# A change to a kernel

A Trainium2 kernel in raw Bass. Each change is traced through the code before it is run; then its result is given, and at the end why.

## The inputs

The reference program's inputs, by name, type and shape:

~~~text
x: float32 [8, 512, 256]
cond_8: float32 [8, 8]
L0_cond_skill_gate: float32 [8, 256, 1024]
L0_cond_skill_up: float32 [8, 256, 1024]
L0_cond_skill_down: float32 [8, 1024, 256]
L0_cond_shared_gate: float32 [256, 1024]
L0_cond_shared_up: float32 [256, 1024]
L0_cond_shared_down: float32 [1024, 256]
L1_cond_W_base: float32 [256, 256]
L1_cond_b_base: float32 [256]
L1_cond_As: float32 [8, 16, 256]
L1_cond_Bs: float32 [8, 256, 16]
~~~

## The kernel

This version passes the check below. Parts that the changes do not touch are left out, as marked.

~~~python
from contextlib import ExitStack
import concourse.bass as bass
from concourse import mybir
ALU = mybir.AluOpType
ACT = mybir.ActivationFunctionType
AX_X = mybir.AxisListType.X
F32 = mybir.dt.float32
F32R = mybir.dt.float32r
U32 = mybir.dt.uint32
P = 128
TOP_K = 2
MOE_SCALE = 1.0 / 12
LORA_SCALE = 32.0 / 16
GATE, UP = 0, 1
# ... lines 15 to 19 left out
PRODUCTS = [(0, A11, B11, True), (2, S1, T1, True), (3, S3, T3, True), (1, S2, T2, True),
            (0, A12, B21, False), (2, S4, B22, False), (3, A22, T4, False)]
NP = len(PRODUCTS)
BANKS = [0, 2, 3, 1]
def cond_resid_kernel(nc, x, cond, skill_gate, skill_up, skill_down, shared_gate, shared_up,
                      shared_down, w_base, b_base, lora_a, lora_b, out):
    B, S, H = x.shape
    E, _, I = skill_gate.shape
    R = lora_a.shape[1]
    HC = H // P
    IC = I // P
    PAIRS = IC // 2
    PW = 2 * P
    TT = S // P
    K = TOP_K * IC
    Q = B // 2
# ... lines 36 to 53 stand in the diff
        def sb(name, shape, dt=F32):
            return ctx.enter_context(nc.sbuf_tensor(name, shape, dt))
        def psum(name):
            return ctx.enter_context(nc.psum_tensor(name, [P, 512], F32))
        def sem(name):
            return ctx.enter_context(nc.semaphore(name))
        wide = sb("wide", [P, PAIRS, 2 * 2 * NP * P], F32R)
        sh_dn = sb("sh_dn", [P, 2 * PAIRS * 2 * H], F32R)
        xc = [sb(f"xc{n}", [P, 2 * NP * S], F32R) for n in range(2)]
        inner_s = [sb(f"inner_{n}", [P, 4, S], F32R) for n in ("hi", "lo")]
        raw01 = sb("raw01", [P, 2, 6 * PW])
        xbuf = sb("xbuf", [P, 12 * PW])
        post = sb("post", [P, 11 * S])
# ... lines 67 to 69 left out
        w_eff = sb("w_eff", [P, HC * H])
# ... lines 71 to 94 left out
        xt_dram = nc.dram_tensor("xt_scratch", [B, P, HC * S], F32, kind="Internal").ap()
        sh_dram = nc.dram_tensor("sh_scratch", [B, P, HC * S], F32, kind="Internal").ap()
        rights_dram = nc.dram_tensor("rights_scratch", [B - 1, P, 2 * NP * HS], F32, kind="Internal").ap()
        LO = 2 * NP * P
        def left(j, hl, part, n):
            at = hl * LO + (part * NP + n) * P
# ... lines 101 to 104 left out
        def left_c(hl, part, c):
            at = hl * LO + (part * NP + S1 + 2 * c) * P
            return wide[:, 0, at:at + 2 * P]
        def shared_down_of(hl, j, p, m):
            at = ((hl * PAIRS + j) * 2 + p) * H + m * P
            return sh_dn[:, at:at + P]
        def shared_down_pair(hl, j):
            at = (hl * PAIRS + j) * 2 * H
            return sh_dn[:, at:at + 2 * H]
        def right(q, hl, n):
            at = (hl * NP + n) * S
            return xc[q % 2][:, at:at + S]
        def xt(r, c):
            at = (r * HC + c) * S
# ... lines 119 to 128 left out
        s_tmp = stage[:, 1, :].rearrange("p (g n c) -> p g n c", g=2, n=4)
# ... lines 130 to 132 left out
        raw = [raw01[:, 0, :], raw01[:, 1, :], xbuf[:, 0:6 * PW], xbuf[:, 6 * PW:12 * PW]]
        def raw_gu(slot):
            return raw[slot][:, 0:4 * PW]
        def raw_dn(slot):
            return raw[slot][:, 4 * PW:6 * PW]
        def raw4(j):
            return raw[j % 2][:, 0:4 * PW].rearrange("p (g n c) -> p g n c", g=2, n=4)
# ... lines 140 to 156 stand in the diff
                return xc[0][:, 4096 + hl * 1024:4096 + (hl + 1) * 1024]
# ... lines 158 to 169 stand in the diff
            if n in (T1, T2, T3, T4):
                return sums_x(par, hl)[:, (n - T1) * HS:(n - T1 + 1) * HS]
            at = {B11: 0, B21: S, B22: S + HS}[n]
            return x_cur(par, hl)[:, at:at + HS]
        def x_cur(par, hl):
            return xc[0][:, par * 2048 + hl * 1024:par * 2048 + (hl + 1) * 1024]
        sums_1 = [x_cur(1, n) for n in range(2)]
        a_s = [xc[1][:, n * H:(n + 1) * H] for n in range(2)]
        bw_s = [xc[1][:, 512 + n * H:512 + (n + 1) * H] for n in range(2)]
        w_eff_s = [xc[1][:, 1024 + n * 512:1024 + (n + 1) * 512] for n in range(2)]
# ... lines 180 to 183 left out
        xf = post[:, 9 * S:11 * S]
# ... lines 185 to 200 left out
        raw_landed = [sem(f"raw_landed{j}") for j in range(PAIRS)]
# ... lines 202 to 208 left out
        xf_landed = sem("xf_landed")
        base_landed = sem("base_landed")
# ... lines 211 to 214 left out
        product_done = sem("product_done")
# ... lines 216 to 219 left out
        down_done = sem("down_done")
# ... lines 221 to 235 left out
        weights_hi = sem("weights_hi")
# ... lines 237 to 240 left out
        w_eff_hi = sem("w_eff_hi")
# ... lines 242 to 248 left out
        sh_inner_ready = sem("sh_inner_ready")
# ... lines 250 to 256 left out
        weights_ready = sem("weights_ready")
        x_ready = sem("x_ready")
# ... lines 259 to 265 left out
        w_eff_done = sem("w_eff_done")
        w_eff_ready = sem("w_eff_ready")
        o_ready = sem("o_ready")
        o_t_done = sem("o_t_done")
        ex_product = sem("ex_product")
        ex_copied = sem("ex_copied")
        ex_v_done = sem("ex_v_done")
        ex_u1_done = sem("ex_u1_done")
        ex_c_done = sem("ex_c_done")
        ex_c22_done = sem("ex_c22_done")
        ex_gelu = sem("ex_gelu")
        ex_mul = sem("ex_mul")
# ... lines 278 to 283 stand in the diff
        ex_t_ready = sem("ex_t_ready")
        ident_zero = sem("ident_zero")
# ... lines 286 to 291 left out
        base_ready = sem("base_ready")
# ... lines 293 to 305 left out
        def products(u, part, n):
            return 8 * PAIRS + NP * matrix_no(u, part) + n + 1
        def rights(q, n):
            return 4 if q == 0 else 4 + NP * (q - 1) + n
# ... lines 310 to 328 stand in the diff
            sg = shared_gate.rearrange("(c p) i -> p c i", p=P)
            su = shared_up.rearrange("(c p) i -> p c i", p=P)
            sd = shared_down.rearrange("(j c p) h -> j p c h", p=P, c=2)
            def load_gate_up(j):
                cols = slice(j * PW, (j + 1) * PW)
                sp.dma_start(raw_part(j % 2, GATE), sg[:, :, cols]).then_inc(sh_landed[j], 16)
                sp.dma_start(raw_part(j % 2, UP), su[:, :, cols]).then_inc(sh_landed[j], 16)
            def load_down(j):
                sp.dma_start(raw_dn(j % 2).rearrange("p (c h) -> p c h", c=2), sd[j]).then_inc(dn_landed[j], 16)
            def load_routed(b, s, pairs):
                e = sp.value_load(top_e[0:1, b, s:s + 1], min_val=0, max_val=E - 1)
                gate = sk_gate[bass.ds(e, 1)].rearrange("e p c i -> (e p) c i")
                up = sk_up[bass.ds(e, 1)].rearrange("e p c i -> (e p) c i")
                down = sk_down[bass.ds(e, 1)].rearrange("e j p c h -> (e j) p c h")
                for j in pairs:
                    if s > 0:
                        sp.wait_ge(weights_ready, b * (TOP_K * PAIRS) + j + 1)
                    else:
                        sp.wait_ge(weights_ready, b * (TOP_K * PAIRS) - PAIRS + j + 1)
# ... lines 348 to 356 stand in the diff
                    for g in range(4):
# ... lines 358 to 360 left out
            def store_xt(qn, r):
# ... lines 362 to 365 left out
                sp.dma_start(xt_dram[2 * qn + r], xbuf[:, r * 2 * S:(r + 1) * 2 * S]).then_inc(xt_stored[r], 16)
# ... lines 367 to 463 left out
            sp.dma_start(xf_first, xt_dram[1]).then_inc(x0_landed, 16)
            sp.wait_ge(ex_t_made, 2)
            fill_slot(3, gate0, up0, down0)
            sp.wait_ge(ex_t_ready, 2)
# ... lines 468 to 470 left out
            load_routed(0, 1, range(0, 2))
            def store_blocks(b):
                rows = out[b].rearrange("(a r t) h -> r t a h", r=32, t=TT)
                for m in range(HC):
                    sp.wait_ge(o_ready, b * 2 + m + 1)
                    for g in range(4):
                        h0 = m * P + 32 * g
                        sp.dma_start(rows[:, :, :, h0:h0 + 32],
                                     o_blk[32 * g:32 * (g + 1), m, :].rearrange("r (t a h) -> r t a h", t=TT, h=32))\
# ... lines 480 to 486 stand in the diff
                    sp.wait_ge(sh_stored, 16 * (B - 2))
# ... lines 488 to 490 left out
                    sp.dma_start(xf, xt_dram[b]).then_inc(xf_landed, 16)
# ... lines 492 to 501 left out
                    sp.wait_ge(sums_stored, 16)
# ... lines 503 to 523 stand in the diff
                row(i * 2 + 1, 1, False, False)
# ... lines 525 to 531 left out
        def _(pool):
# ... lines 533 to 571 left out
            for u in range(NU):
# ... lines 573 to 592 left out
                if q > 0:
                    c22(u, UP)
# ... lines 595 to 599 left out
                if u < PAIRS - 1:
                    pool.wait_ge(sh_landed[u + 1], 32)
# ... lines 602 to 613 stand in the diff
                G.tensor_tensor(s1, a21, a22, ALU.add).then_inc(ex_s1_made, 1)
                G.tensor_tensor(s3, a11, a21, ALU.subtract)
                pool.wait_ge(ex_s1_made, 2 * st + 1)
                G.tensor_tensor(s2, s1, a11, ALU.subtract).then_inc(ex_s1_made, 1)
                pool.wait_ge(ex_s1_made, 2 * st + 2)
                G.tensor_tensor(s4, a12, s2, ALU.subtract).then_inc(ex_s_made, 1)
            def ex_c22(b, n_s):
                st = seven_no(b, n_s)
                pool.wait_ge(ex_v_done, st + 1)
                pool.wait_ge(ex_u1_done, st + 1)
                for part in (GATE, UP):
                    half = slice(part * HS, (part + 1) * HS)
# ... lines 626 to 631 stand in the diff
                    done = G.tensor_tensor(base[:, part], base[:, part], xf[:, part], ALU.add)
# ... lines 633 to 654 stand in the diff
            row(B - 1, False, True)
        @block.tensor
        def _(pe):
# ... lines 658 to 663 left out
            def output(j, part, t, bank):
# ... lines 665 to 667 left out
                last.then_inc(product_done, 1)
# ... lines 669 to 770 left out
            for u in range(1, NU):
# ... lines 772 to 776 left out
                else:
                    matrix(u, GATE)
                    shared_down_part(u - 1, 0)
                    matrix(u, UP)
                    shared_down_part(u - 1, 1)
            def project(par, k, dst, part):
                j, p = k % IC // 2, k % 2
                for c in range(HC):
                    last = product(dst[:], [ex_gu(hl, j, part, c, p) for hl in range(2)],
                                   [x_cur(par, hl)[:, c * S:(c + 1) * S] for hl in range(2)],
                                   c == 0, c == HC - 1)
                return last
# ... lines 789 to 799 stand in the diff
                    elif n == 3:
                        pe.wait_ge(gelu_done, whole(b, k, first))
                    elif n in (4, 5):
                        pe.wait_ge(ex_copied, 2 * st + n - 3)
                    else:
# ... lines 805 to 811 stand in the diff
            def down_chunk(k, first):
                return 1 - k % 2 if k // 2 in sevens_of(first) else k % 2
            def down(b, k, first):
                j, p = k % IC // 2, down_chunk(k, first)
                pe.wait_ge(inner_ready, b * K + k + 1)
                for m in range(HC):
                    last = product(ps_acc[m][:], [ex_dn(hl, j, p, m) for hl in range(2)],
                                   [v[:, k % 4, :] for v in inner_s], k == 0, k == K - 1)
                    if k == K - 1 and m < HC - 1:
                        last.then_inc(sum_done, 1)
                last.then_inc(down_done, 1)
# ... lines 823 to 884 left out
            def row(b, par, first, steps=range(K)):
                for k in steps:
# ... lines 887 to 901 left out
                    st = seventh(b, k, first)
# ... lines 903 to 951 left out
        def _(act):
            def take_hi(dst, src):
                return nc.scalar.copy(dst, src)
# ... lines 955 to 959 left out
            def split_sums(j):
                act.wait_ge(s_made, j + 1)
                act.wait_ge(product_done, 8 * (j + 1))
                take_hi(lefts(j, 0, slice(0, 2), S2, S1 + 1), s_tmp).then_inc(left_hi, 1)
# ... lines 964 to 970 left out
            def split_right(qn, n, src):
                if qn > 0 and n == B11:
                    if qn > 1:
                        act.wait_ge(product_done, products(PAIRS * (qn - 1) - 1, UP, NP - 1)
# ... lines 975 to 977 left out
                if qn > 0 and n in (B11, B21, B22):
                    act.wait_ge(xt_in, 4 * (qn - 1) + (3 if n == B11 else 4))
                    take_hi(both(right(qn, 0, n)), src).then_inc(right_hi, 1)
                else:
                    take_hi(right(qn, 0, n), src).then_inc(right_hi, 1)
# ... lines 983 to 995 stand in the diff
            act.wait_ge(ident_ready, 1)
            gelu_of(table[:], ident[:, 0:1])
            def inner_part(u, t):
# ... lines 999 to 1001 left out
                take_hi(inner_s[0][:, t, :], i_t[t]).then_inc(sh_inner_hi, 1)
            def gelu_block(u, t, bank):
                act.wait_ge(product_done, blocks(u, GATE, t))
# ... lines 1005 to 1007 left out
            def copy_out(u, part):
                m = matrix_no(u, part)
                for n, to, bank in ((0, u1, 0), (1, v57, 2)):
                    act.wait_ge(product_done, products(u, part, n))
# ... lines 1012 to 1126 left out
                        .then_inc(o_t_done, 1)
            def layer1_hi(b):
# ... lines 1129 to 1145 stand in the diff
                    if n == 0:
                        act.wait_ge(ex_mul, 3 * st)
                    nc.scalar.copy(to, ring[bank][:]).then_inc(ex_copied, 1)
            def ex_gelu_of(b, k, n_s, first):
                st = seven_no(b, n_s)
                act.wait_ge(ex_product, st * NP + 5)
                act.wait_ge(mul_done, whole(b, k, first))
                gelu_of(gelu[0][:, 0:HS], ring[0][:, 0:HS]).then_inc(ex_gelu, 1)
                act.wait_ge(ex_c_done, 2 * st + 1)
                gelu_of(gelu[0][:, HS:S], ex_c12[:, 0:HS]).then_inc(ex_gelu, 1)
                act.wait_ge(ex_c_done, 2 * st + 2)
                act.wait_ge(ex_c22_done, st + 1)
                gelu_of(gelu[1].rearrange("p (t n) -> p t n", t=2), ex_c2[:, :, 0:HS]).then_inc(ex_gelu, 1)
            def ex_inner_hi(b, k, n_s):
                st = seven_no(b, n_s)
                for i in range(2):
                    act.wait_ge(ex_mul, 3 * st + 2 + i)
                    act.wait_ge(down_done, b * K + k + i - 3)
                    take_hi(inner_s[0][:, k % 4 + i, :], inner[i]).then_inc(inner_hi, 1)
            def row(b, par, first, last):
# ... lines 1166 to 1187 stand in the diff
                    act.wait_ge(gate_done, whole(b, k, first) + 1)
                    if k < 2 and first:
                        act.wait_ge(sh_mul, 4 * (NU - 1) + k + 1)
                    elif k // 2 - 1 in sevens_of(first) or k < 2:
                        act.wait_ge(ex_mul, 3 * seventh(b, k, first))
                    else:
# ... lines 1194 to 1205 stand in the diff
                        if not first:
                            act.wait_ge(fold_done, b)
                        nc.scalar.activation(bw_s[0], b_t[:], ACT.Identity, scale=coef_now[:, par, TOP_K:TOP_K + 1])\
                            .then_inc(bw_hi, 1)
                    act.wait_ge(mul_done, whole(b, k, first) + 1)
                    if k >= 4 or not first:
                        act.wait_ge(down_done, b * K + k - 3)
                    else:
                        act.wait_ge(sh_down_done, 2 * NU - 1 + k // 2)
                    take_hi(inner_s[0][:, k % 4, :], inner[k % 2]).then_inc(inner_hi, 1)
# ... lines 1216 to 1223 stand in the diff
                    if first and k == CONST_STEP:
                        act.wait_ge(layer1_landed, 6 * 16)
# ... lines 1226 to 1238 stand in the diff
                row(i * 2 + 1, 1, False, False)
                row(i * 2 + 2, 0, False, False)
            row(B - 1, 1, False, True)
            for n, (c, cols) in enumerate(LAST_PARTS):
                act.wait_ge(x1_done, (B - 1) * 2 + n + 1)
                take_hi(x1_s[0][:, c, cols], x1[:, c * S:(c + 1) * S][:, cols]).then_inc(x1_hi, 1)
        @block.vector
        def _(dve):
            V = nc.vector
            def take_lo(dst, src, hi):
                return V.tensor_tensor(dst, src, hi.bitcast(F32), ALU.subtract)
# ... lines 1250 to 1253 left out
            def split_sums(j):
                dve.wait_ge(left_hi, LEFT_SUMS[j])
                take_lo(lefts(j, 1, slice(0, 2), S2, S1 + 1), s_tmp, lefts(j, 0, slice(0, 2), S2, S1 + 1))\
                    .then_inc(left_ready, 1)
            def split_shared_down(j):
                dve.wait_ge(sh_dn_hi, j + 1)
                take_lo(shared_down_pair(1, j), raw_dn(j % 2), shared_down_pair(0, j)).then_inc(sh_dn_ready, 1)
            def split_right(qn, n, src, done):
                dve.wait_ge(right_hi, done)
                if qn > 0 and n in (B11, B21, B22):
                    take_lo(both(right(qn, 1, n)), src, both(right(qn, 0, n))).then_inc(right_ready, 1)
                else:
                    take_lo(right(qn, 1, n), src, right(qn, 0, n)).then_inc(right_ready, 1)
            def turn_x(qn, r):
                dve.wait_ge(x_landed[r], 16 + 128 * qn)
                if qn > 1:
                    dve.wait_ge(right_hi, rights(qn - 1, NP))
                    dve.wait_ge(right_ready, rights(qn - 1, NP))
                dve.wait_ge(xt_stored[r], 16 * qn)
                blk = x_blk1 if qn == 1 and r == 1 else x_blk
                for c in range(HC):
                    V.transpose(xt(r, c), blk[:, c, :]).then_inc(xt_in, 1)
# ... lines 1276 to 1286 stand in the diff
                if u > 0:
                    dve.wait_ge(sh_inner_hi, 4 * (u - 1) + t + 1)
                V.tensor_tensor(i_t[t], g_t[t], ring[bank][:], ALU.mult).then_inc(sh_mul, 1)
            def sums(u, part):
                m = matrix_no(u, part)
                dve.wait_ge(product_done, products(u, part, 2))
                dve.wait_ge(copied, 2 * m + 2)
                V.tensor_tensor(v57, ring[3][:], v57, ALU.add).then_inc(v_done, 1)
                dve.wait_ge(product_done, products(u, part, 3))
                V.tensor_tensor(u1, ring[1][:], u1, ALU.add).then_inc(u1_done, 1)
            def off_diagonals(u, part):
                m = matrix_no(u, part)
                dve.wait_ge(u1_done, m + 1)
                for n in range(2):
                    to = (g_t if part == GATE else i_t)[1 + n]
                    dve.wait_ge(product_done, products(u, part, 5 + n))
# ... lines 1303 to 1463 left out
            def layer1_sum(b):
                dve.wait_ge(base_ready, b + 1)
                for m in range(HC):
                    if m < HC - 1:
                        dve.wait_ge(sum_done, b + 1)
                    else:
                        dve.wait_ge(down_done, b * K + K)
                    V.tensor_tensor(x1[:, m * S:(m + 1) * S], ps_acc[m][:], base[:, m * S:(m + 1) * S],
                                    ALU.add).then_inc(x1_done, 1)
            def layer1_lo(b):
                dve.wait_ge(x1_hi, b * 2 + 2)
                take_lo(x1_s[1], x1.rearrange("p (c s) -> p c s", c=HC), x1_s[0]).then_inc(x1_ready, 1)
            def turn_output(b):
# ... lines 1477 to 1485 stand in the diff
            def ex_seven(b, par, k, n_s):
                st = seven_no(b, n_s)
                s = k // IC
                dve.wait_ge(ex_product, st * NP + 3)
                dve.wait_ge(ex_copied, 2 * st + 2)
                V.tensor_tensor(ex_v, ring[3][:], ex_v, ALU.add).then_inc(ex_v_done, 1)
                dve.wait_ge(ex_product, st * NP + 4)
                V.tensor_tensor(ex_u1, ring[1][:], ex_u1, ALU.add).then_inc(ex_u1_done, 1)
                dve.wait_ge(ex_gelu, 3 * st + 1)
                dve.wait_ge(inner_ready, b * K + k)
                ex_inner(par, s, inner[0][:, 0:HS], gelu[0][:, 0:HS], ring[0][:, HS:S])
                dve.wait_ge(ex_product, st * NP + 6)
                dve.wait_ge(ex_u1_done, st + 1)
                V.tensor_tensor(ex_c12, ring[2][:], ex_u1, ALU.add).then_inc(ex_c_done, 1)
                dve.wait_ge(ex_product, st * NP + 7)
                V.tensor_tensor(ex_c21, ring[3][:], ex_u1, ALU.add).then_inc(ex_c_done, 1)
                dve.wait_ge(ex_gelu, 3 * st + 2)
                dve.wait_ge(ex_c_done, 2 * st + 1)
                ex_inner(par, s, inner[0][:, HS:S], gelu[0][:, HS:S], ex_c12[:, HS:S])
                dve.wait_ge(ex_gelu, 3 * st + 3)
                dve.wait_ge(ex_c_done, 2 * st + 2)
                dve.wait_ge(ex_mul, 3 * st + 2)
                ex_inner(par, s, inner[1].rearrange("p (t n) -> p t n", t=2),
                         gelu[1].rearrange("p (t n) -> p t n", t=2), ex_c2[:, :, HS:S])
                for i in range(2):
                    dve.wait_ge(inner_hi, b * K + k + i + 1)
                    take_lo(inner_s[1][:, k % 4 + i, :], inner[i], inner_s[0][:, k % 4 + i, :])                        .then_inc(inner_ready, 1)
            def row(b, par, first, last):
                split_at = SPLIT_FIRST if first else SPLIT_LATER
                sums_at = SUMS_FIRST if first else SUMS_LATER
                def split_pair(pr):
                    if pr < 2 * PAIRS:
# ... lines 1518 to 1527 stand in the diff
                    take_lo(x_cur(1 - par, 1)[:, cols], xf[:, cols], x_cur(1 - par, 0)[:, cols]).then_inc(x_ready, 1)
                for k in range(K):
                    s = k // IC
# ... lines 1531 to 1542 stand in the diff
                    if k % 2 == 0 and (k // 2 - 1 in sevens_of(first) or (k == 0 and not first)):
                        dve.wait_ge(inner_ready, b * K + k)
# ... lines 1545 to 1551 left out
                    V.scalar_tensor_tensor(out=inner[k % 2], in0=gelu[k % 2], scalar=coef_now[:, par, s:s + 1],
                                           in1=ring[2 + k % 2][:], op0=ALU.mult, op1=ALU.mult)\
                        .then_inc(mul_done, 1)
                    if k == L1_STEP + 1 and not first:
                        turn_output(b - 1)
# ... lines 1557 to 1563 stand in the diff
                        dve.wait_ge(bw_hi, b + 1)
                        V.scalar_tensor_tensor(out=bw_s[1], in0=b_t[:], scalar=coef_now[:, par, TOP_K:TOP_K + 1],
                                               in1=bw_s[0].bitcast(F32), op0=ALU.mult, op1=ALU.subtract)\
                            .then_inc(bw_ready, 1)
                    dve.wait_ge(inner_hi, b * K + k + 1)
                    take_lo(inner_s[1][:, k % 4, :], inner[k % 2], inner_s[0][:, k % 4, :])\
# ... lines 1570 to 1589 stand in the diff
                take_lo(x1_s[1][:, c, cols], x1[:, c * S:(c + 1) * S][:, cols], x1_s[0][:, c, cols])\
# ... lines 1591 to 1596 left out
            dve.wait_ge(base_ready, B)
            for c in range(HC):
                if c == 0:
                    dve.wait_ge(sum_done, B)
                else:
                    dve.wait_ge(down_done, B * K)
                for half in range(2):
                    cols = LAST_PARTS[2 * c + half][1]
# ... lines 1605 to 1634 left out
~~~

## The check

Each version is built for the chip and then run in the instruction-level simulator with its race detector on. The run must end, and the outputs must be finite and agree with the reference within bounds. A version can fail by a data race, a semaphore race, a deadlock, NaN or inf, wrong values, a read of memory that it has not written, or a refusal by the build. The simulator fills memory that was never written with NaN and refuses most reads of bytes that still belong to an earlier tile. The race detector takes semaphore waits and drains, with what follows from them, as order. Queue order serves between TensorE's matmuls and transposes, except in the row-tile case below; on another engine it does not order a compute instruction's write after an earlier compute instruction's read, whatever the distance. It also counts as data races, when nothing orders them, two engines on one PSUM bank and 32-partition quadrant, reads included; two matmuls from different row tiles of one tiling mode into one bank and quadrant; and two Pool instructions in which different Q7 cores both read or both write the same 16 partitions, the cores being counted from each operand's start partition. A wait on an engine's compute instruction covers its earlier compute instructions. Most reads of SBUF or PSUM bytes last written under another tensor's name are refused, padding included.

## Change 1, to the kernel above

~~~diff
--- before.py
+++ after.py
@@ -36,18 +36,20 @@
     NU = Q * PAIRS
     assert HC == 2 and TT == 4 and E * R == P and H == 256 and S == 512 and E == 8
     assert PAIRS == 4 and Q == 4
-    L1_STEP = 4
+    L1_STEP = 6
     CONST_STEP = 3
     BW_STEP = 5
     COEF_STEP = 13
-    FOLD_STEP = 8
-    W_EFF_STEP = 9
-    W_EFF_FIRST_STEP = 10
-    W_EFF_LO_STEP = 12
-    X_STEP = 8
+    FOLD_STEP = 12
+    W_EFF_STEP = 13
+    W_EFF_LO_STEP = 14
+    X_STEP = 12
+    X_FIRST_STEP = 6
+    X1_LO_STEP = 4
     TURN_STEP = 4
-    SEVEN = [1, 3, 5, 7]
-    FIRST_SEVEN = SEVEN[1:]
+    SEVEN = [1, 2, 4, 5, 7]
+    FIRST_SEVEN = SEVEN[2:]
+    WHOLE_FIRST = len(SEVEN) - len(FIRST_SEVEN)
     NS = len(SEVEN)
     HS = S // 2
     with ExitStack() as ctx:
@@ -140,17 +142,24 @@
         def raw_part(slot, part):
             return raw[slot][:, part * 2 * PW:(part + 1) * 2 * PW].rearrange("p (c i) -> p c i", c=HC)
         EX = 6 * PW
+        GROUP = 3 * PW
+        def groups(v):
+            return v.rearrange("p (g n) -> p g n", g=2)
+        def routed_part(slot, part):
+            return groups(raw[slot])[:, part, 0:2 * PW].rearrange("p (c i) -> p c i", c=HC)
         def ex_all(hl, j):
             return wide[:, j, hl * EX:(hl + 1) * EX]
-        def ex_gu_all(hl, j):
-            return wide[:, j, hl * EX:hl * EX + 4 * PW]
-        def ex_dn_all(hl, j):
-            return wide[:, j, hl * EX + 4 * PW:(hl + 1) * EX]
+        def gu_of(v):
+            return groups(v)[:, :, 0:2 * PW]
+        def dn_of(v):
+            return groups(v)[:, :, 2 * PW:GROUP]
+        def but_a21(v):
+            return groups(v)[:, :, P:GROUP]
         def ex_gu(hl, j, part, c, p):
-            at = hl * EX + (part * HC + c) * PW + p * P
+            at = hl * EX + part * GROUP + c * PW + p * P
             return wide[:, j, at:at + P]
         def ex_dn(hl, j, p, m):
-            at = hl * EX + 4 * PW + p * H + m * P
+            at = hl * EX + p * GROUP + 2 * PW + m * P
             return wide[:, j, at:at + P]
         def sums_x(par, hl):
             if par == 0:
@@ -158,12 +167,12 @@
             return sh_dn[:, 2048 + hl * 1024:2048 + (hl + 1) * 1024]
         def sums_x_all(par):
             return xc[0][:, 4096:6144] if par == 0 else sh_dn[:, 2048:4096]
-        def sums_w(n_s, hl):
-            at = 2048 + n_s % 2 * 2048 + hl * 1024
+        def sums_w(par, n_s, hl):
+            at = 2048 + (par + n_s) % 2 * 2048 + hl * 1024
             return xc[1][:, at:at + 1024].rearrange("p (g n c) -> p g n c", g=2, n=4)
-        def ex_left(n_s, hl, part, n):
+        def ex_left(par, n_s, hl, part, n):
             if n in (S1, S2, S3, S4):
-                return sums_w(n_s, hl)[:, part, n, :]
+                return sums_w(par, n_s, hl)[:, part, n, :]
             c, p = {A11: (0, 1), A12: (1, 1), A22: (1, 0)}[n]
             return ex_gu(hl, SEVEN[n_s] % PAIRS, part, c, p)
         def ex_right(par, hl, n):
@@ -278,6 +287,7 @@
         ex_s1_made = sem("ex_s1_made")
         ex_s_made = sem("ex_s_made")
         ex_s_hi = sem("ex_s_hi")
+        ex_s_split = sem("ex_s_split")
         ex_t1_made = sem("ex_t1_made")
         ex_t_made = sem("ex_t_made")
         ex_t_hi = sem("ex_t_hi")
@@ -310,19 +320,19 @@
         LEFT_BLOCKS = [3, 4, 6, 8]
         LEFT_SUMS = [5, 7, 9, 10]
         LAST_PARTS = [(c, slice(h * S // 2, (h + 1) * S // 2)) for c in range(2) for h in range(2)]
-        SPLIT_FIRST = {0: 2, 2: 3, 5: 4, 6: 5, 9: 6, 10: 7, 13: 8, 14: 9}
-        SPLIT_LATER = {1: 2, 4: 3, 6: 5, 9: 6, 10: 7, 13: 8, 14: 9}
-        SUMS_FIRST = {4: 1, 8: 2, 12: 3}
-        SUMS_LATER = {0: 0, 8: 2, 12: 3}
+        SPLIT_FIRST = {0: 2, 2: 3, 5: 4, 7: 5, 8: 6, 10: 7, 12: 8, 14: 9}
+        SPLIT_LATER = {1: 2, 2: 3, 6: 4, 7: 5, 8: 6, 10: 7, 12: 8, 14: 9}
+        SUMS_FIRST = {4: 2, 7: 3, 10: 4, 13: 5}
+        SUMS_LATER = {1: 1, 4: 2, 7: 3, 10: 4, 13: 5}
         def sevens_of(first):
             return FIRST_SEVEN if first else SEVEN
         def seventh(b, k, first):
-            return sum(2 * pr < k for pr in sevens_of(first)) + (0 if first else b * NS - 1)
+            return sum(2 * pr < k for pr in sevens_of(first)) + (0 if first else b * NS - WHOLE_FIRST)
         def whole(b, k, first):
             now = k - 2 * sum(2 * pr < k for pr in sevens_of(first))
-            return now if first else b * (K - 2 * NS) + 2 + now
+            return now if first else b * (K - 2 * NS) + 2 * WHOLE_FIRST + now
         def seven_no(b, n_s):
-            return b * NS + n_s - 1
+            return b * NS + n_s - WHOLE_FIRST
         block = ctx.enter_context(nc.Block())
         @block.sync
         def _(sp):
@@ -348,9 +358,9 @@
                     fill_slot(j, gate, up, down)
             def fill_slot(j, gate, up, down):
                 cols = slice(j * PW, (j + 1) * PW)
-                sp.dma_start(raw_part(j, GATE), gate[:, :, cols]).then_inc(raw_landed[j], 16)
-                sp.dma_start(raw_part(j, UP), up[:, :, cols]).then_inc(raw_landed[j], 16)
-                sp.dma_start(raw_dn(j).rearrange("p (c h) -> p c h", c=2), down[j]).then_inc(raw_landed[j], 16)
+                sp.dma_start(routed_part(j, GATE), gate[:, :, cols]).then_inc(raw_landed[j], 16)
+                sp.dma_start(routed_part(j, UP), up[:, :, cols]).then_inc(raw_landed[j], 16)
+                sp.dma_start(dn_of(raw[j]), down[j]).then_inc(raw_landed[j], 16)
             def load_x_blocks(b, blk):
                 rows = x[b].rearrange("(a r t) h -> r t a h", r=32, t=TT)
                 for c in range(HC):
@@ -480,7 +490,7 @@
                             .then_inc(out_landed, 16)
             def row(b, par, first, last):
                 if not first and not last:
-                    sp.wait_ge(ex_product, (b * NS - 1) * NP)
+                    sp.wait_ge(ex_product, (b * NS - WHOLE_FIRST) * NP)
                     load_rights(b, par)
                 if first:
                     sp.wait_ge(sh_mul, 4 * NU)
@@ -503,21 +513,28 @@
                     sp.wait_ge(sh_down_done, 2 * NU)
                     sp.dma_start(sums_x_all(1).bitcast(F32).rearrange("p (l n t) -> p l n t", l=2, n=4), sums_place)\
                         .then_inc(rights_landed, 16)
+                    tokens(b)
+                    load_routed(b, 1, range(2, PAIRS))
+                    load_routed(b + 1, 0, range(0, 2))
                 else:
+                    load_routed(b, 1, range(2, 3))
                     sp.wait_ge(x1_ready, b)
                     sp.wait_ge(sh_stored, 16 * B)
                     sp.dma_start(base, sh_dram[b]).then_inc(base_landed, 16)
-                load_routed(b, 1, range(2, PAIRS))
+                    load_routed(b, 1, range(3, 4))
+                    if not last:
+                        load_routed(b + 1, 0, range(0, 1))
+                    store_blocks(b - 1)
+                    if not last:
+                        load_routed(b + 1, 0, range(1, 2))
+                        tokens(b)
                 if not last:
-                    sp.wait_ge(base_ready, b + 1)
-                    sp.wait_ge(x_ready, b + 1)
-                    sp.dma_start(xf, xt_dram[b + 1]).then_inc(xf_landed, 16)
-                    load_routed(b + 1, 0, range(0, 1))
-                if not first:
-                    store_blocks(b - 1)
-                if not last:
-                    load_routed(b + 1, 0, range(1, PAIRS))
+                    load_routed(b + 1, 0, range(2, PAIRS))
                     load_routed(b + 1, 1, range(0, 2))
+            def tokens(b):
+                sp.wait_ge(base_ready, b + 1)
+                sp.wait_ge(x_ready, b + 1)
+                sp.dma_start(xf, xt_dram[b + 1]).then_inc(xf_landed, 16)
             row(0, 0, True, False)
             sp.wait_ge(rights_stored, 32 * (Q - 1))
             with sp.Fori(0, (B - 2) // 2) as i:
@@ -602,12 +619,13 @@
                     pool.wait_ge(left_hi, LEFT_SUMS[u])
                     pool.wait_ge(left_ready, LEFT_SUMS[u])
                     left_sums(u + 1)
-            def sums_of_weights(b, n_s):
+            def sums_of_weights(b, n_s, b_first=False):
                 s_, j = divmod(SEVEN[n_s], PAIRS)
                 st = seven_no(b, n_s)
                 pool.wait_ge(raw_landed[j], b * (48 * TOP_K) + 48 * (s_ + 1))
-                pool.wait_ge(weights_ready, b * (TOP_K * PAIRS) + (SEVEN[n_s - 1] + 1 if n_s else 0))
-                v = raw_gu(j).rearrange("p (g c i) -> p g c i", g=2, c=HC)
+                if not (b_first and SEVEN[n_s] == FIRST_SEVEN[0]):
+                    pool.wait_ge(ex_s_split, st)
+                v = gu_of(raw[j]).rearrange("p g (c i) -> p g c i", c=HC)
                 a11, a12 = v[:, :, 0, P:PW], v[:, :, 1, P:PW]
                 a21, a22 = v[:, :, 0, 0:P], v[:, :, 1, 0:P]
                 s1, s2, s3, s4 = (s_tmp[:, :, n, :] for n in (S1, S2, S3, S4))
@@ -626,6 +644,7 @@
                     last = G.tensor_tensor(ex_v[:, half], ex_v[:, half], ex_u1[:, half], ALU.add)
                 last.then_inc(ex_c22_done, 1)
             def row_sum(b):
+                pool.wait_ge(xf_landed, b * 16 + 16)
                 pool.wait_ge(base_landed, b * 16 + 16)
                 for n in range(4):
                     part = slice(n * HS, (n + 1) * HS)
@@ -633,22 +652,23 @@
                 done.then_inc(base_ready, 1)
             def row(b, first, last):
                 if first:
+                    row_sum(b)
                     pool.wait_ge(sh_stored, 16 * B)
-                    sums_of_weights(b, 1)
-                    row_sum(b)
-                    ex_c22(b, 1)
-                    sums_of_weights(b, 2)
+                    sums_of_weights(b, 2, True)
                 else:
-                    sums_of_weights(b, 1)
                     ex_c22(b, 0)
-                    row_sum(b)
                     sums_of_weights(b, 2)
                     ex_c22(b, 1)
                 sums_of_weights(b, 3)
+                sums_of_weights(b, 4)
                 ex_c22(b, 2)
+                if not first:
+                    row_sum(b)
+                ex_c22(b, 3)
                 if not last:
                     sums_of_weights(b + 1, 0)
-                ex_c22(b, 3)
+                    sums_of_weights(b + 1, 1)
+                ex_c22(b, 4)
             row(0, True, False)
             with pool.Fori(1, B - 1) as i:
                 row(i, False, False)
@@ -789,11 +809,13 @@
             def seven_products(b, par, k, n_s, first):
                 st = seven_no(b, n_s)
                 for n, (bank, a_, b_, opens) in enumerate(PRODUCTS):
-                    if n == 0:
+                    if n == 1 and first:
+                        pe.wait_ge(ex_t_ready, 1)
+                    if n < 4 and k // 2 - 1 in sevens_of(first):
+                        pe.wait_ge([ex_mul, ex_c_done, ex_c_done, ex_u1_done][n], [3 * st - 2, 2 * st - 1, 2 * st, st][n])
+                    elif n == 0:
                         pe.wait_ge(gelu_done, whole(b, k - 1, first))
                     elif n == 1:
-                        if first:
-                            pe.wait_ge(ex_t_ready, 1)
                         pe.wait_ge(mul_done, whole(b, k - 1, first))
                     elif n == 2:
                         pe.wait_ge(mul_done, whole(b, k, first))
@@ -805,7 +827,7 @@
                         pe.wait_ge(ex_v_done, st + 1)
                     for part in (GATE, UP):
                         last = product(ring[bank][:, part * HS:(part + 1) * HS],
-                                       [ex_left(n_s, hl, part, a_) for hl in range(2)],
+                                       [ex_left(par, n_s, hl, part, a_) for hl in range(2)],
                                        [ex_right(par, hl, b_) for hl in range(2)],
                                        opens and part == GATE, True, True)
                     last.then_inc(ex_product, 1)
@@ -983,13 +1005,16 @@
             def split_routed_gu(b, s, j, freed, count):
                 act.wait_ge(raw_landed[j], b * (48 * TOP_K) + 48 * (s + 1))
                 act.wait_ge(freed, count)
-                take_hi(ex_gu_all(0, j), raw_gu(j))
+                take_hi(gu_of(ex_all(0, j)), gu_of(raw[j]))
             def split_routed_dn(j):
-                take_hi(ex_dn_all(0, j), raw_dn(j)).then_inc(weights_hi, 1)
-            def split_routed(b, s, j, freed, count):
+                take_hi(dn_of(ex_all(0, j)), dn_of(raw[j])).then_inc(weights_hi, 1)
+            def split_routed(b, s, j, seven, freed, count):
                 act.wait_ge(raw_landed[j], b * (48 * TOP_K) + 48 * (s + 1))
                 act.wait_ge(freed, count)
-                take_hi(ex_all(0, j), raw[j]).then_inc(weights_hi, 1)
+                if seven:
+                    take_hi(but_a21(ex_all(0, j)), but_a21(raw[j])).then_inc(weights_hi, 1)
+                else:
+                    take_hi(ex_all(0, j), raw[j]).then_inc(weights_hi, 1)
             def split_sums_x(to, b):
                 act.wait_ge(ex_t_made, b + 1)
                 take_hi(to[0], t_tmp).then_inc(ex_t_hi, 1)
@@ -1129,17 +1154,18 @@
                 for c in range(HC):
                     act.wait_ge(x1_done, b * 2 + c + 1)
                     take_hi(x1_s[0][:, c, :], x1[:, c * S:(c + 1) * S]).then_inc(x1_hi, 1)
-            def split_sums_w(b, n_s):
+            def split_sums_w(b, par, n_s, b_first):
                 st = seven_no(b, n_s)
                 act.wait_ge(ex_s_made, st + 1)
-                act.wait_ge(ex_product, st * NP)
-                take_hi(sums_w(n_s, 0), s_tmp).then_inc(ex_s_hi, 1)
+                if not b_first or SEVEN[n_s] > FIRST_SEVEN[1]:
+                    act.wait_ge(ex_product, (st - 1) * NP)
+                take_hi(sums_w(par, n_s, 0), s_tmp).then_inc(ex_s_hi, 1)
             def ex_copy_out(b, n_s, first):
                 st = seven_no(b, n_s)
                 if first and SEVEN[n_s] == FIRST_SEVEN[0]:
                     act.wait_ge(turned_w, 1)
                     act.wait_ge(a_ready, 1)
-                elif n_s == 1:
+                elif SEVEN[n_s] == L1_STEP // 2 + 1:
                     act.wait_ge(o_ready, b * 2)
                 for n, to, bank in ((0, ex_u1, 0), (1, ex_v, 2)):
                     act.wait_ge(ex_product, st * NP + n + 1)
@@ -1166,22 +1192,35 @@
                 split_at = SPLIT_FIRST if first else SPLIT_LATER
                 sums_at = SUMS_FIRST if first else SUMS_LATER
                 def split_pair(pr):
+                    seven = pr % (2 * PAIRS) in sevens_of(first and pr < 2 * PAIRS)
                     if pr >= 2 * PAIRS:
                         if not last:
-                            split_routed(b + 1, 0, pr - 2 * PAIRS, down_done, b * K + 2 * pr - 6)
+                            split_routed(b + 1, 0, pr - 2 * PAIRS, seven, down_done, b * K + 2 * pr - 6)
                     elif pr >= PAIRS:
-                        split_routed(b, 1, pr - PAIRS, down_done, b * K + 2 * pr - 6)
+                        split_routed(b, 1, pr - PAIRS, seven, down_done, b * K + 2 * pr - 6)
                     elif first:
-                        split_routed(b, 0, pr, product_done, products(NU - PAIRS + pr, UP, NP - 1))
+                        split_routed(b, 0, pr, seven, product_done, products(NU - PAIRS + pr, UP, NP - 1))
                     else:
-                        split_routed(b, 0, pr, down_done, b * K + 2 * pr - 6)
+                        split_routed(b, 0, pr, seven, down_done, b * K + 2 * pr - 6)
+                def split_sums(n_s):
+                    if n_s < NS:
+                        split_sums_w(b, par, n_s, first)
+                    elif not last:
+                        split_sums_w(b + 1, 1 - par, n_s - NS, False)
+                def fold_hi():
+                    act.wait_ge(w_eff_done, b + 1)
+                    take_hi(w_eff_s[0], w_eff[:]).then_inc(w_eff_hi, 1)
                 for k in range(K):
                     if k // 2 in sevens_of(first):
                         if k % 2 == 0:
                             n_s = SEVEN.index(k // 2)
                             ex_copy_out(b, n_s, first)
+                            if k in sums_at:
+                                split_sums(sums_at[k])
                             if k in split_at:
                                 split_pair(split_at[k])
+                            if k == W_EFF_LO_STEP:
+                                fold_hi()
                             ex_gelu_of(b, k, n_s, first)
                             ex_inner_hi(b, k, n_s)
                         continue
@@ -1194,12 +1233,9 @@
                         act.wait_ge(mul_done, whole(b, k - 1, first))
                     gelu_of(gelu[k % 2], ring[k % 2][:]).then_inc(gelu_done, 1)
                     if k in sums_at:
-                        split_sums_w(b, sums_at[k])
+                        split_sums(sums_at[k])
                     if k in split_at:
                         split_pair(split_at[k])
-                    if k == W_EFF_LO_STEP:
-                        act.wait_ge(w_eff_done, b + 1)
-                        take_hi(w_eff_s[0], w_eff[:]).then_inc(w_eff_hi, 1)
                     if k == (BW_STEP if first else 0):
                         act.wait_ge(b_t_done, 1)
                         act.wait_ge(coef_ready, b + 1)
@@ -1216,8 +1252,6 @@
                     if k == 1 and not first:
                         layer1_hi(b - 1)
                     if k == L1_STEP and not first:
-                        split_sums_w(b, 1)
-                        split_pair(4)
                         add_bias(b - 1)
                     if first and k == 1:
                         acc0_to_stage(Q - 1)
@@ -1226,13 +1260,13 @@
                         act.wait_ge(product_done, products(NU - 1, UP, NP - 1))
                         act.wait_ge(rights_stored, 32 * (Q - 1))
                         take_hi(a_s[0], a_nat).then_inc(a_hi, 1)
-                    if k == X_STEP and not last:
+                    if k == (X_FIRST_STEP if first else X_STEP) and not last:
                         act.wait_ge(xf_landed, b * 16 + 32)
                         if first:
                             act.wait_ge(sums_stored, 16)
                             take_hi(x_cur(1, 0), xf).then_inc(x_hi, 1)
                         else:
-                            act.wait_ge(ex_product, (b * NS - 1) * NP)
+                            act.wait_ge(ex_product, (b * NS - WHOLE_FIRST) * NP)
                             take_hi(x_cur(1 - par, 0)[:, HS:S], xf[:, HS:S]).then_inc(x_hi, 1)
             row(0, 0, True, False)
             with act.Fori(0, (B - 2) // 2) as i:
@@ -1276,11 +1310,12 @@
             def split_sums_x(to, b):
                 dve.wait_ge(ex_t_hi, b + 1)
                 take_lo(to[1], t_tmp, to[0]).then_inc(ex_t_ready, 1)
-            def split_routed(b, s, j, sums_follow):
+            def split_routed(b, s, j, seven):
                 dve.wait_ge(weights_hi, b * (TOP_K * PAIRS) + PAIRS * s + j + 1)
-                last = take_lo(ex_all(1, j), raw[j], ex_all(0, j))
-                if not sums_follow:
-                    last.then_inc(weights_ready, 1)
+                if seven:
+                    take_lo(but_a21(ex_all(1, j)), but_a21(raw[j]), but_a21(ex_all(0, j))).then_inc(weights_ready, 1)
+                else:
+                    take_lo(ex_all(1, j), raw[j], ex_all(0, j)).then_inc(weights_ready, 1)
             def mul_block(u, t, bank):
                 dve.wait_ge(sh_gelu, nth(u, t))
                 dve.wait_ge(product_done, blocks(u, UP, t))
@@ -1477,9 +1512,9 @@
                 dve.wait_ge(out_landed, b * 128)
                 dve.wait_ge(o_t_done, b * 2 + 2)
                 V.transpose(stage[:, 0, :], post[:, 0:2 * S]).then_inc(o_ready, 2)
-            def split_sums_w(b, n_s):
+            def split_sums_w(b, par, n_s):
                 dve.wait_ge(ex_s_hi, seven_no(b, n_s) + 1)
-                take_lo(sums_w(n_s, 1), s_tmp, sums_w(n_s, 0)).then_inc(weights_ready, 1)
+                take_lo(sums_w(par, n_s, 1), s_tmp, sums_w(par, n_s, 0)).then_inc(ex_s_split, 1)
             def ex_inner(par, s, to, g, up):
                 V.scalar_tensor_tensor(out=to, in0=g, scalar=coef_now[:, par, s:s + 1], in1=up,
                                        op0=ALU.mult, op1=ALU.mult).then_inc(ex_mul, 1)
@@ -1518,10 +1553,18 @@
                         split_routed(b, pr // PAIRS, pr % PAIRS, pr in sevens_of(first))
                     elif not last:
                         split_routed(b + 1, 0, pr - 2 * PAIRS, pr - 2 * PAIRS in SEVEN)
+                def split_sums(n_s):
+                    if n_s < NS:
+                        split_sums_w(b, par, n_s)
+                    elif not last:
+                        split_sums_w(b + 1, 1 - par, n_s - NS)
                 def fold_sum():
                     dve.wait_ge(fold_done, b + 1)
                     dve.wait_ge(w_id_done, HC)
                     V.tensor_tensor(w_eff[:], ps_misc[0][:], w_id[:], ALU.add).then_inc(w_eff_done, 1)
+                def fold_lo():
+                    dve.wait_ge(w_eff_hi, b + 1)
+                    take_lo(w_eff_s[1], w_eff[:], w_eff_s[0]).then_inc(w_eff_ready, 1)
                 def rest_of_x():
                     dve.wait_ge(x_hi, b + 2)
                     cols = slice(0, 2 * S) if first else slice(HS, S)
@@ -1531,12 +1574,14 @@
                     if k // 2 in sevens_of(first):
                         if k % 2 == 0:
                             ex_seven(b, par, k, SEVEN.index(k // 2))
-                            if k == W_EFF_FIRST_STEP and first:
-                                fold_sum()
+                            if k == X1_LO_STEP and not first:
+                                layer1_lo(b - 1)
+                            if k in sums_at:
+                                split_sums(sums_at[k])
                             if k in split_at:
                                 split_pair(split_at[k])
-                            if k == 2:
-                                layer1_lo(b - 1)
+                            if k == W_EFF_LO_STEP:
+                                fold_lo()
                         continue
                     dve.wait_ge(gelu_done, whole(b, k, first) + 1)
                     dve.wait_ge(up_done, whole(b, k, first) + 1)
@@ -1557,7 +1602,7 @@
                     if k == 1 and not first:
                         layer1_sum(b - 1)
                     if k in sums_at:
-                        split_sums_w(b, sums_at[k])
+                        split_sums(sums_at[k])
                     if k in split_at:
                         split_pair(split_at[k])
                     if k == (BW_STEP if first else 0):
@@ -1570,20 +1615,14 @@
                         .then_inc(inner_ready, 1)
                     if first and k == 1:
                         acc1_to_stage(Q - 1)
-                    if k == L1_STEP and not first:
-                        split_sums_w(b, 1)
-                        split_pair(4)
                     if k == CONST_STEP and first:
                         layer1_constants()
-                    if k == X_STEP and not last:
+                    if k == (X_FIRST_STEP if first else X_STEP) and not last:
                         rest_of_x()
-                    if k == W_EFF_STEP and not first:
+                    if k == W_EFF_STEP:
                         fold_sum()
                     if k == COEF_STEP and not last:
                         V.tensor_copy(coef_now[:, 1 - par, :], coef[:, b + 1, :]).then_inc(coef_ready, 1)
-                    if k == W_EFF_LO_STEP:
-                        dve.wait_ge(w_eff_hi, b + 1)
-                        take_lo(w_eff_s[1], w_eff[:], w_eff_s[0]).then_inc(w_eff_ready, 1)
             def last_lo(n):
                 c, cols = LAST_PARTS[n]
                 dve.wait_ge(x1_hi, (B - 1) * 2 + n + 1)
~~~

### Trace

1. The diff in order.
- Constants: L1_STEP, FOLD_STEP, W_EFF_STEP, W_EFF_LO_STEP and X_STEP move. SEVEN becomes [1,2,4,5,7], FIRST_SEVEN [4,5,7], WHOLE_FIRST 2.
- Views: routed weights become two groups of 768 columns in `raw` and `wide`. `but_a21` skips 128 columns. `sums_w` takes `par`.
- New semaphore `ex_s_split`.
- Tables SPLIT_*, SUMS_*; counts `seventh`, `whole`, `seven_no`.
- SP: fill_slot destinations and the order of loads, tokens and stores.
- Pool: the wait in sums_of_weights, the xf wait in row_sum, row order.
- PE: waits before the first four products of a seven that follows a seven.
- ACT and DVE: split without A21, sums by table, fold and X moved.

2. Counts. NS=5. First row: `seven_no(0,2..4)` = 0,1,2. Row 1: 1*5+0-2 = 3 up to 7. `seventh(1,0)` = 5-2 = 3. First row whole steps: 16-6 = 10. `whole(1,0)` = 1*6+4 = 10. A middle row b=2: `seven_no` starts at 8 and row 1 ended at 7. All join without a gap.

3. Layout. `ex_gu`: part*768 + c*256 + p*128; `gu_of` covers 0:512 of each group. `ex_dn`: p*768+512+m*128; `dn_of` covers 512:768. fill_slot uses the same groups. `but_a21` drops columns 0:128 of each group, c=0, p=0. `ex_left` names only A11 (0,1), A12 (1,1), A22 (1,0) and the sums, and Pool reads a21 from raw, not from wide. The unsplit bytes have no reader.

4. Does PE wait for sums that now raise `ex_s_split`? No printed PE line waits on it. DVE formerly raised weights_ready after the sums; now `take_lo(but_a21(...)).then_inc(weights_ready, 1)` raises it after the pair's split. A wait on an engine's compute instruction covers its earlier compute instructions, so the sums must precede the split on DVE. Pair 4: sums at k=4, split at 5 (first) or 6 (later). Pair 5: both at 7, with `if k in sums_at` first. Pair 7: both at 10, sums first. Next row's pair 1: 13 before 14. Pair 2 of a later row: both at k=1, sums first. In the seven branch the sums also come first. A weights_ready wait for the pair therefore covers the sums; the exact PE wait lies in omitted lines.

5. Raw slot reuse. SP waits weights_ready for the slot's previous pair. For a seven pair that follows the DVE sums, which waited ex_s_hi, which waited ex_s_made from Pool. Pool's raw read is covered.

6. s_tmp. Pool waits `ex_s_split, st`, the count of all earlier sums; DVE had waited ex_s_hi, so ACT's read is done too. For st=0 the wait is skipped, but `sh_stored, 16 * B` stands before it, after the last shared stage stores. This closes as far as the printed lines go.

7. sums_w slots: (par+n_s)%2. As NS is odd, this equals the parity of 5b+n_s, so slots alternate across rows. ACT waits `(st - 1) * NP`: the user two back is st-2, done at (st-1)*7. First row n_s 2 and 3 skip the wait; ACT's split of pair 3 at k=2 has already waited for the last shared product, and at k=3 ACT waits `rights_stored`, which together free xc[1] before k=4.

8. PSUM after consecutive sevens, k=4 then st: bank 0 waits ex_mul 3st-2 (previous first ex_inner read ring[0], itself after ACT's gelu); bank 2 waits ex_c_done 2st-1 (ex_c12); bank 3 waits 2st (ex_c21); bank 1 waits ex_u1_done st. ACT's copies of banks 0 and 2 precede those DVE operations through ex_copied. After two whole steps the old waits apply: k=8 first row, whole(0,7)=7 covers k=6. The Trainium skill makes same-bank overlap an error; each reader here is awaited.

9. SBUF of consecutive sevens. `act.wait_ge(ex_mul, 3 * st)` precedes the ex_u1 copy, so gelu, ex_u1, ex_v and ex_c are all read out before reuse. inner[0] waits inner_ready b*K+k.

10. Can the queues lock? Row b later: DVE k=1 splits n_s 1; Pool does ex_c22(0) at k=2, then sums 2, then ex_c22(1). ACT at k=4 needs ex_s_made of sums 2 before its gelu, and Pool makes sums 2 before ex_c22(1), needing the k=1 split and pair 4's load. Sums 3 needs the DVE split at k=4; sums 4 the one at 7; ex_c22(2) serves k=8. Then row_sum raises base_ready, and SP passes tokens after store_blocks (o_ready at DVE k=7) and pair 5's weights (k=7). ACT needs xf at k=12. Sums of the next row: slot 1 is loaded before tokens, slot 2 after it; Pool's n_s 1 waits DVE k=13, then ex_c22(4) serves k=14. No cycle.

11. First row: Pool's row_sum(0) runs first, on xf and base, whose loads SP issues before tokens(0); ACT takes xf at k=6. Last row: load (b,1,2), base, load (b,1,3), stores; nothing for b+1. `split_sums(5)` is guarded by `not last` on both ACT and DVE.

12. base and xf. row_sum(b) waits xf_landed 16b+16; tokens(b) overwrites xf only after base_ready b+1 and x_ready b+1. base is loaded after x1_ready b, raised by layer1_lo at k=4; layer1_hi is at ACT k=1. Closed.

13. Output and fold. L1_STEP=6 and 7 are whole steps; ACT's gelu at k=6 waits all ex_mul of the k=4 seven before add_bias. ex_copy_out for pair 4 (=6//2+1) waits o_ready 2b. FOLD at 12, fold_sum at 13 (whole), fold_hi at ACT k=14 before its gelu, fold_lo after ex_seven on DVE. fold_hi needs only DVE k=13. No loop.

14. split freed counts: pair 3 at k=2 needs down_done 16b, which DVE's layer1_sum at k=1 already needed. Pair 5 at 7 needs 16b+4; pair 6 at k=8 needs 16b+6, downs of the k=4 seven, whose inner_ready precedes. PE's exact down placement and the early callers of split_routed_gu are omitted, so the new group layout against the shared lefts in wide stays unproven there.

15. Forecast. Nothing printed fails. The riskiest new access is PE's read of sums_w without its own ex_s_split wait, closed by `if k in sums_at` standing before `if k in split_at` and the weights_ready increment on the split. The residue of risk is a race in omitted lines. A pass is expected.

Verdict before the run: it passes the check (chance of passing: 73 in 100).

### Result

The version passed the check.

## Why change 1 passed

A near version failed with a data race:

~~~text
RaceCondition: Single-core race (core 0)
READ(post) without proper synchronization with prior op WRITE(post) that updates xf_landed to 16, but this READ only waited on xf_landed >= 0. The prior op is SDMA packets on HWDGE queue of SP (qSPDynamicHW) engines 0,1,2,3,4,5,6,7,8,9,10,11,12,13,14,15 (#116 on engine 0).
Prior Instruction I-287 :  SP DMACopy wait:S[sh_inner_ready]>=64 out=[dt.float32@post_set+4608:[[5632, 128], [1, 1024]]] in=[dt.float32@xt_scratch_set:[[1024, 128], [1, 1024]]] queue=qSPDynamicHW mode=Copy oob_is_err=True cce_op=AluOpType.bypass single_packet=False ant_dge_precooked=True  update:S[xf_landed]+=16
[cut]
~~~

From that version to this one:

~~~diff
--- before.py
+++ after.py
@@ -645,4 +645,5 @@
                 last.then_inc(ex_c22_done, 1)
             def row_sum(b):
+                pool.wait_ge(xf_landed, b * 16 + 16)
                 pool.wait_ge(base_landed, b * 16 + 16)
                 for n in range(4):
~~~

The change moves `row_sum(b)` to the front of Pool's first row, ahead of `pool.wait_ge(sh_stored, 16 * B)` and every weight sum. It adds `xf` into `base`, and SP fills the two with separate DMAs. In row 0, `pool.wait_ge(base_landed, b * 16 + 16)` proves that `base` has landed, but not that `xf` has. The Trainium skill's DMA page states that two DMAs are not ordered by sharing an engine or queue; the completion semaphore is the order.

What keeps it right is the added `pool.wait_ge(xf_landed, b * 16 + 16)`, which is 16 for row 0. The near version differs in that line alone. Its message names a read of `post` that waited on `xf_landed >= 0` against I-287, the write that brings it to 16. I-287 writes `post` from 4608, which is 9 * 512, for 1024 columns: that is `xf`. The reader is not printed, but it is likely the add of `row_sum(0)`.

The kernel before the change had no such wait either. There `row_sum(0)` came after the `sh_stored` wait and `sums_of_weights(b, 1)`, with its waits on `raw_landed` and `weights_ready`; likely these carried the order, through lines left out.

On a chip. No chip run of this version is shown, and a pass in the simulator leaves that open.

The trace in hindsight. The forecast was right. Step 12 decided it: "row_sum(b) waits xf_landed 16b+16" is exactly the wait whose removal fails, and step 11 saw that `row_sum(0)` now runs first. The two were not joined: step 15 ranked the `sums_w` read as the riskiest new access, while the near run shows that `xf` was the place where one line decides. Steps 4, 6 and 14 rested partly on left-out lines: PE's weight wait, what `sh_stored` follows, and the early split calls. The pass settles these for the simulator's checks only.

To carry over. When a block moves ahead of other waits on its engine, list every buffer it reads and find a wait that covers each DMA that fills one; the landing of one load says nothing about a load issued after it.
